# A change to a kernel

A Trainium2 kernel in raw Bass. Each change is traced through the code before it is run; then its result is given, and at the end why.

## The inputs

The reference program's inputs, by name, type and shape:

~~~text
L0_attn_x: float32 [8, 512, 128]
L0_attn_Wq: float32 [128, 128]
L0_attn_bq: float32 [128]
L0_attn_Wdown: float32 [128, 32]
L0_attn_bdown: float32 [32]
L0_attn_Wup: float32 [32, 256]
L0_attn_bup: float32 [256]
L0_attn_Wout: float32 [128, 128]
L0_attn_bout: float32 [128]
L0_ffn_ln1_weight: float32 [128]
L0_ffn_ln1_bias: float32 [128]
L0_ffn_ln2_weight: float32 [128]
L0_ffn_ln2_bias: float32 [128]
L0_ffn_qkv_weight: float32 [192, 128]
L0_ffn_proj_weight: float32 [128, 128]
L0_ffn_router_weight: float32 [128, 8]
L0_ffn_moe_w1: float32 [8, 128, 256]
L0_ffn_moe_w2: float32 [8, 256, 128]
~~~

## The kernel

This version passes the check below. Parts that the changes do not touch are left out, as marked.

~~~python
from contextlib import ExitStack
import numpy as np
import concourse.bass as bass
from concourse import mybir
F32 = mybir.dt.float32
BF16 = mybir.dt.bfloat16
U32 = mybir.dt.uint32
ALU = mybir.AluOpType
ACT = mybir.ActivationFunctionType
AX_X = mybir.AxisListType.X
P = 128
S, T, D = 8, 512, 128
TT = T // P
NT = S * TT
H, HD = 16, 8
LAT = 32
G, QH = 4, 4
GW = (QH + 2) * HD
QKV = G * GW
E, FF, TOPK = 8, 256, 2
FH = FF // P
CAP = int(np.ceil(S * T * TOPK / E * 1.25))
CT = CAP // P
SLOTS = E * CAP
HALVES = NT * E // P
# ... lines 26 to 46 stand in the diff
    expert_d = nc.dram_tensor("expert_rows", (SLOTS + TOPK * CAP, D), F32, kind="Internal").ap()
    with ExitStack() as ctx:
        def sb(name, shape, dt=F32):
            return ctx.enter_context(nc.sbuf_tensor(name, shape, dt))
# ... lines 51 to 54 left out
        def room(of, at, *shape):
            n = int(np.prod(shape))
            names = [f"a{k}" for k in range(len(shape))]
            return of[:, at:at + n].rearrange(f"p ({' '.join(names)}) -> p {' '.join(names)}", **dict(zip(names, shape)))
        first = dict(identf=identf, ln1w=ln1w, wqkv=wqkv, ln1b=ln1b, wrouter=wrouter, ln2w=ln2w)
# ... lines 60 to 65 left out
        C = {n: sb("c_" + n, sizes[n], BF16 if n in ("tri", "allones", "earlier") else F32) for n in [*first, *later]}
# ... lines 67 to 76 left out
        xr = room(rows_all, 0, S, TT, D)
        qkv_h = sb("qkv_h", [P, 3, S, TT * D])
        q_all, k_all, v_all = (qkv_h[:, i] for i in range(3))
        prod = sb("prod", [P, 6 * H * H * HD])
        prodA, prodB, prodC = (room(prod, i * 2 * H * H * HD, 2, H * H * HD) for i in range(3))
        zeros = room(prodC[:, 1, :], 0, 1, ROW)
        score = sb("score", [P, 2, TT * H * H])
        hmax = sb("hmax", [P, 2, TT * H])
        hsum = sb("hsum", [P, 2, TT * H])
        stat = sb("stat", [P, NT, 6])
        rows_of = "mean spread dev dev_z inv inv_z off off_z dif sq ratio mean2 dev2 inv2 off2".split()
# ... lines 88 to 95 stand in the diff
        less0, only0 = room(flat, 7168, P), room(flat, 7296, P)
        wqkv_s, router_s = room(flat, 7424, QKV), room(flat, 7616, E)
        spread2, spread2b, wprojT = room(flat, 7680, P), room(flat, 7808, P), room(flat, 7936, P)
        rlog = room(flat, 8064, NT, E)
        rtmp = room(flat, 8320, NT, E)
# ... lines 101 to 108 left out
        prodB_C = room(prod, 2 * H * H * HD, 4, H * H * HD)
        value_buf = [prodB_C[:, a, :] for a in range(TT)]
        UNIT = S * (S + 1) // 2 * QH * HD
        def from_key(kind, par, t):
            at = (t * S - t * (t - 1) // 2) * QH * HD
# ... lines 114 to 134 left out
        banks = ps("banks", [P, 8 * T])
        bank = [banks[:, i * T:(i + 1) * T] for i in range(8)]
        smax = bank[VALUE_BANK][:, S * G * HD:S * G * HD + 2 * S * QH].rearrange("p (l m) -> p l m", l=2)
        names = """first_in consts_in filled folds_made scaled_made wz_ready wz_kept lat_ready lat_kept wx_ready wx_kept
            router_made turned_w_kept router_ready router_kept wpx_kept
            moments spread_done dev_done off_done zb_done zb_part xn_done turned turn_kept piece_ready piece_kept ratio_done
# ... lines 141 to 149 stand in the diff
        moe_in = [sem(f"moe_in{i}") for i in range(S)]
        xe_in = [sem(f"xe_in{i}") for i in range(2 * 3)]
        block = ctx.enter_context(nc.Block())
        def wait_past(eng, name, count):
            if count > 0:
                eng.wait_ge(W[name] if isinstance(name, str) else name, count)
# ... lines 156 to 158 left out
        PARTS = 3 + 3 * FH + 3
# ... lines 160 to 167 left out
        def piece_bank(k):
            if k < S:
                return (PIECE_BANK, SUM_BANK)[k % 2]
            return PIECE_BANK + (k % 2 if k >= PIECES.index(("px", 2, 0)) else 0)
        def bank_free(k):
            return max([i + 1 for i in range(k) if piece_bank(i) == piece_bank(k)], default=0)
        def block_key(h, par, t):
# ... lines 175 to 193 stand in the diff
        def pv_product(eng, s, a):
            p = score[:, s % 2, a * H * H:(a + 1) * H * H].rearrange("p (h g) -> p h g", g=H)
            v = v_all[:, s, a * D:(a + 1) * D]
            if head_outside(s):
                return eng.tensor_tensor(value_buf[a].rearrange("p (h g d) -> p h g d", g=H, h=H),
# ... lines 199 to 204 left out
        def _(sp):
            def load_x(h):
                sp.dma_start(xn_all[:, h], x.rearrange("s (a p) d -> p a s d", p=P)[:, h]).then_inc(x_in[h], 16)
            load_x(0)
            for n, src in first.items():
                sp.dma_start(C[n][:], src).then_inc(W["first_in"], 16)
            for h in range(1, TT):
                load_x(h)
            for n, src in later.items():
                sp.dma_start(C[n][:], src).then_inc(W["consts_in"], 16)
            sp.wait_ge(W["zero_done"], 1)
            for k in range(CT):
                sp.dma_start(slots_d[k * E * P:(k + 1) * E * P, :].rearrange("(p a) d -> p a d", p=P),
                             zeros.broadcast_to([P, E, ROW])).then_inc(W["zero_out"], 16)
            for s in range(S):
                sp.dma_start(expert_d[1 + s * E * P:1 + (s + 1) * E * P, :].rearrange("(p a) d -> p a d", p=P),
                             zeros[:, :, 0:D].broadcast_to([P, E, D])).then_inc(W["zero_rows"], 16)
            def load_weights(e):
                sp.dma_start(w1_sb[:, e % 2], w1[e]).then_inc(w_in[e % 2], 16)
                sp.dma_start(w2_sb[:, e % 2], w2[e].rearrange("(f p) d -> p f d", p=P)).then_inc(w_in[e % 2], 16)
# ... lines 225 to 230 left out
            sp.wait_ge(W["index_done"], 1)
            sp.wait_ge(W["scattered"], 16 * NT * TOPK)
            sp.wait_ge(W["piece_ready"], len(PIECES))
            load_rows(0)
            load_rows(1)
            sp.dma_start(xr, x.rearrange("s (a p) d -> p (s a) d", p=P).rearrange("p (s a) d -> p s a d", a=TT)).then_inc(W["tail_in"], 16)
            for e in range(E - 2):
                sp.wait_ge(W["part_kept"], PARTS * e + 3)
                sp.wait_ge(W["told"], e + 1)
                load_rows(e + 2)
                sp.wait_ge(W["part_ready"], PARTS * (e + 1))
                load_weights(e + 2)
            for par in range(2):
                sp.wait_ge(ye_out[par], 16 * CT * (E // 2))
            for s in range(S):
# ... lines 246 to 252 stand in the diff
        @block.vector
        def _(dve):
            V = nc.vector
# ... lines 256 to 274 left out
            def spreads(h, end, mean, dev, done):
# ... lines 276 to 283 left out
                V.scalar_tensor_tensor(dev, dif, float(D // 4), sq, ALU.mult, ALU.add).then_inc(W[done], 1)
            def scales(h, end, nth):
                dve.wait_ge(W["dev_done"], nth)
                at = rows_of.index("inv")
# ... lines 288 to 292 left out
            def twice_normed(h):
                for s in range(S // 2, S):
                    i = V.tensor_scalar(zb[:, h % 2, s, 1:], xn_all[:, h, s, 1:], mrow("mean", h)[:, s:s + 1], mrow("inv_z", h)[:, s:s + 1],
                                        ALU.subtract, ALU.mult)
                i.then_inc(W["zb_done"], 1)
            def normed(h):
                dve.wait_ge(W["zb_part"], h + 1)
                dve.wait_ge(W["zb_done"], h + 1)
                for s in range(S):
                    i = V.tensor_scalar(xn_all[:, h, s, :], xn_all[:, h, s, :], mrow("mean", h)[:, s:s + 1], mrow("inv", h)[:, s:s + 1],
                                        ALU.subtract, ALU.mult)
                i.then_inc(W["xn_done"], 1)
            def fold():
                dve.wait_ge(W["first_in"], n_first)
                V.tensor_scalar(keep[:], C["identf"][:, 0:1], -1.0, 1.0, ALU.mult, ALU.add)
                V.tensor_copy(only0[:, 0:1], C["ln1b"][:])
                V.tensor_scalar(less0, C["identf"][:], C["identf"][:, 0:1], None, ALU.subtract).then_inc(W["folds_made"], 1)
# ... lines 310 to 351 left out
            def keep_unit(u):
# ... lines 353 to 357 left out
                for l in range(2):
                    at = (2 * par + l) * QH * HD
# ... lines 360 to 391 left out
            def choices(h, end, nth):
# ... lines 393 to 400 left out
                for k in range(TOPK):
                    hot = by_token(onehot[:, k], h, end)
                    top = mrow("dif" if k == 0 else "sq", h, end)
# ... lines 404 to 437 left out
            V.tensor_tensor(tmp1[:], mrow("sq", 0, TT), mrow("dif", 0, TT), ALU.subtract).then_inc(W["diff_done"], 1)
# ... lines 439 to 443 left out
            gates = gate[:].rearrange("p k (a s) -> p k a s", s=S)
# ... lines 445 to 456 left out
            step(V.scalar_tensor_tensor(placed[:, 0, 0:TOPK * NT // E].rearrange("p n e -> p (n e)").rearrange("p (k n) -> p k n", k=TOPK), dump, 1.0, other[:], ALU.add, ALU.mult))
            behind = placed[:, 0, 0:TOPK * NT // E].rearrange("p n e -> p (n e)").rearrange("p (k n) -> p k n", k=TOPK)
            V.scalar_tensor_tensor(scatter_at[:], slot[:], -1.0, behind, ALU.add, ALU.add).then_inc(W["index_done"], 1)
            def own(ins):
# ... lines 461 to 504 stand in the diff
                V.tensor_tensor(k_all[:, s].rearrange("p (m d) -> p m d", d=HD), src.rearrange("p (m d) -> p m d", d=HD),
                                hsum[:, s % 2].unsqueeze(2).broadcast_to([P, TT * H, HD]), ALU.mult).then_inc(W["ao_done"], 1)
            def gated(s):
# ... lines 508 to 514 stand in the diff
            dve.wait_ge(W["zero_rows"], 16 * S)
            pairs(0, 0)
            pairs(0, 1)
            for s in range(S):
# ... lines 519 to 538 stand in the diff
            def turn(kind, h, g, src):
                k, dst = turn_of(kind, h, g)
                wait_past(pe, "turn_kept", k - 2)
# ... lines 542 to 545 left out
            pe.wait_ge(W["filled"], 2)
            pe.wait_ge(W["folds_made"], 1)
            pe.wait_ge(W["scaled_made"], 1)
# ... lines 549 to 568 stand in the diff
            M.matmul(bank[6][:, 0:D], less0, C["wq"][:], start=True, stop=False)
            M.matmul(bank[6][:, 0:D], C["identf"][0:1, :], C["bq"][:], start=False, stop=True)
            pe.wait_ge(W["lat_kept"], 1)
            M.matmul(bank[6][:, D:2 * D], m33[:], C["wupk"][:], start=True, stop=True)
            M.matmul(bank[6][:, 2 * D:3 * D], m33[:], C["wupv"][:], start=True, stop=True).then_inc(W["wx_ready"], 1)
# ... lines 574 to 577 left out
            M.matmul(bank[7][:, 2 * E:3 * E], wprojT, router_s, start=True, stop=True).then_inc(W["router_ready"], 1)
            def turn_normed(h):
                pe.wait_ge(W["xn_done"], h + 1)
                for g in range(2):
                    turn("x", h, g, xn_all[:, h])
            def value_sums(u):
                par = u % 2
                pe.wait_ge(W["piece_kept"], S)
                pe.wait_ge(W["pv_prod"], u + 1)
                wait_past(pe, "unit_kept", u)
                total = bank[SUM_BANK].rearrange("p (l m d) -> p l m d", l=2, d=HD)
                for t in range(S):
                    i = M.matmul(total[:, :, t * QH:, :], C["identf"][:], from_key(1, par, t).rearrange("p l (m d) -> p l m d", d=HD),
                                 start=(t == 0), stop=(t == S - 1))
                i.then_inc(W["pv_ready"], 1)
            def turn_block(h):
                pe.wait_ge(W["unit_kept"], 2 * h + 2)
                for g in range(2):
                    turn("b", h, g, block_out[:, h % 2])
            def project_block(h):
                if h == 0:
                    pe.wait_ge(W["wpx_kept"], 1)
                    pe.wait_ge(W["wx_kept"], 1)
                wait_past(pe, "proj_read", h)
                wait_past(pe, "h1_done", h)
                for b, lo, hi in PROJ_GROUPS:
                    pe.wait_ge(W["turn_kept"], turn_of("b", h, 0 if hi <= TT else 1)[0])
                    for s in range(lo, hi):
                        i = M.matmul(bank[b][:, (s - lo) * PQ:(s - lo + 1) * PQ], bT[:, s * P:(s + 1) * P], wpx, start=True, stop=True)
                    i.then_inc(W["proj_ready"], 1)
            def project_heads(s):
                pe.wait_ge(W["wx_kept"], 1)
                pe.wait_ge(W["turn_kept"], turn_of("x", TT - 1, s // TT)[0])
# ... lines 611 to 631 stand in the diff
            for h in range(HALVES):
                i = M.matmul(bank[1][:, h * P:(h + 1) * P], mask[:, h * P:(h + 1) * P], C["allones"][:], start=True, stop=True)
            i.then_inc(W["tot_ready"], 1)
            M.matmul(bank[0][:, 0:NT * E], C["tri"][:], mask, start=True, stop=False)
# ... lines 636 to 640 left out
            def expert(e):
                par = e % 2
                def free(k):
                    if PARTS * e + k >= BANKS:
                        pe.wait_ge(W["part_kept"], PARTS * e + k - BANKS + 1)
                    return bank[k % BANKS]
                for q in range(3):
                    dst = free(q)
# ... lines 649 to 653 left out
                for f in range(FH):
                    for m, (at, n) in enumerate(chunks):
                        dst = free(3 + 3 * f + m)
                        pe.wait_ge(W["part_kept"], PARTS * e + m + 1)
                        M.matmul(dst[:, 0:n], w1_sb[:, par, f * P:(f + 1) * P], xeT[:, at:at + n],
                                 start=True, stop=True).then_inc(W["part_ready"], 1)
                for q in range(3):
                    dst = free(3 + 3 * FH + q)
                    pe.wait_ge(W["part_kept"], PARTS * e + 3 + 3 * (FH - 1) + q + 1)
                    for a in range(4 * q, min(4 * q + 4, CT)):
                        for f in range(FH):
# ... lines 665 to 685 stand in the diff
                wait_past(pe, "attn_done", s)
                for a in range(TT):
                    i = M.transpose(bank[OUT_BANK][:, a * P:(a + 1) * P], k_all[:, s, a * D:(a + 1) * D], C["identf"][:])
                i.then_inc(W["ao_ready"], 1)
                pe.wait_ge(W["aoT_done"], s + 1)
                M.matmul(bank[OUT_BANK].rearrange("p (a d) -> p a d", a=TT), C["ones1"][:], C["bout"][:].unsqueeze(1).broadcast_to([1, TT, D]), start=True, stop=False)
                for a in range(TT):
                    i = M.matmul(bank[OUT_BANK][:, a * D:(a + 1) * D], aoT[:, a * P:(a + 1) * P], C["wout"][:], start=False, stop=(a == TT - 1))
                i.then_inc(W["attn_ready"], 1)
            def tail_sum(s):
                wait_past(pe, "silu_done", s - BANKS + 1)
                dst = bank[s % BANKS].rearrange("p (a d) -> p a d", a=TT)
                M.matmul(dst, C["identf"][:], xn_all[:, :, s, :], start=True, stop=False)
                pe.wait_ge(moe_in[s], 16)
                for k in range(TOPK):
                    i = M.matmul(dst, C["identf"][:], yg[:, s, :, k, :], start=False, stop=(k == TOPK - 1))
                i.then_inc(W["tail_sum"], 1)
# ... lines 703 to 741 stand in the diff
            A = nc.scalar
            def twice_normed(h):
                act.wait_ge(W["off_done"], min(h, 1) + 1)
                if h >= 2:
                    act.wait_ge(W["turned"], turn_of("z", h - 2, 1)[0])
                for s in range(S // 2 if h < 2 else S):
                    i = A.activation(zb[:, h % 2, s, 1:], xn_all[:, h, s, 1:], ACT.Identity, bias=mrow("off_z", h)[:, s:s + 1], scale=mrow("inv_z", h)[:, s:s + 1])
                i.then_inc(W["zb_part"], 1)
            def normed(h):
                act.wait_ge(W["zb_part"], h + 1)
                wait_past(act, "zb_done", min(h + 1, 2))
                for s in range(S):
                    i = A.activation(xn_all[:, h, s, :], xn_all[:, h, s, :], ACT.Identity, bias=mrow("off", h)[:, s:s + 1], scale=mrow("inv", h)[:, s:s + 1])
                i.then_inc(W["xn_done"], 1)
            def keep_turned(kind, h, g, dst):
                k, src = turn_of(kind, h, g)
                act.wait_ge(W["turned"], k)
                A.copy(dst[:, g * T:(g + 1) * T], src[:]).then_inc(W["turn_kept"], 1)
            def keep_z(h):
                if h >= 2:
                    act.wait_ge(W["piece_ready"], piece_of("qkv", h - 2, 0)[0])
                for g in range(2):
                    keep_turned("z", h, g, zT[:, h % 2])
            def keep_qkv(h, pieces):
                for j in pieces:
                    k, src = piece_of("qkv", h, j)
                    act.wait_ge(W["piece_ready"], k)
                    two = src[:, 0:2 * ZQ].rearrange("p (a c) -> p a c", a=2)
                    A.copy(block_q[:, h, :, 2 * j:2 * j + 2, :].rearrange("p g a c -> p a g c"), two[:, :, 0:D].rearrange("p a (g c) -> p a g c", g=G))
                    A.copy(block_kv[:, h, 2 * j:2 * j + 2, :], two[:, :, D:]).then_inc(W["piece_kept"], 1)
            def keep_normed(h):
                for g in range(2):
                    k, src = turn_of("x", h, g)
                    act.wait_ge(W["turned"], k)
                    A.activation(v_all[:, g * TT:(g + 1) * TT, h * D:(h + 1) * D], src[:].rearrange("p (s d) -> p s d", s=TT), ACT.Identity,
                                 bias=C["identf"][:, 0:1], scale=keep[:]).then_inc(W["turn_kept"], 1)
            def keep_block(h):
                wait_past(act, "proj_ready", 3 * h)
                for g in range(2):
                    keep_turned("b", h, g, bT)
            def keep_heads(s):
                for a in range(TT):
                    k, src = piece_of("px", s, a)
# ... lines 785 to 791 stand in the diff
                        i = A.copy(qkv_h[:, :, s, at], three)
                    i.then_inc(W["piece_kept"], 1)
            def place_values(h):
                act.wait_ge(W["piece_kept"], piece_of("qkv", h, 0)[0])
                wait_past(act, "pv_prod", 2 * h)
                A.copy(bank[VALUE_BANK][:, 0:S * G * HD].rearrange("p (s g d) -> p s g d", s=S, g=G),
                       block_kv[:, h, :, 0:QKV - D].rearrange("p s (g w) -> p s g w", g=G)[:, :, :, HD:]).then_inc(W["v_placed"], 1)
            def exponentials_of_unit(u):
                act.wait_ge(W["s_diff"], u + 1)
                A.activation(sc2[u % 2], sc2[u % 2], ACT.Exp, scale=SCALE).then_inc(W["s_exp"], 1)
# ... lines 802 to 804 left out
            def rows_of_slots(h):
                act.wait_ge(W["off2_done"], 1 if h < TT - 1 else 2)
                act.wait_ge(W["qk_prod"], 2 * TT * S)
                for s in range(S):
                    i = A.activation(z2x[:, h, s, 2:2 + D], xn_all[:, h, s, :], ACT.Identity, bias=mrow("off2", h)[:, s:s + 1], scale=mrow("inv2", h)[:, s:s + 1])
                i.then_inc(W["z2_done"], 1)
# ... lines 811 to 818 left out
            A.activation(router_s, C["wrouter"][:], ACT.Copy, scale=C["ln2w"][:]).then_inc(W["scaled_made"], 1)
# ... lines 820 to 823 left out
            A.copy(wz[:, QKV:], bank[5][:, QKV:ZQ]).then_inc(W["wz_kept"], 1)
            keep_z(0)
            keep_qkv(0, (3, 2))
            first_roots(1, TT, 2)
            keep_qkv(0, (1, 0))
# ... lines 829 to 844 stand in the diff
            A.copy(m33[0:LAT, 0:1], C["bdown"][:]).then_inc(W["lat_kept"], 1)
            A.activation(spread2, C["identf"][:], ACT.Identity, bias=C["ln2w"][:], scale=0.0)
            A.activation(spread2b, C["identf"][:], ACT.Identity, bias=C["ln2b"][:], scale=0.0).then_inc(W["router_made"], 1)
            A.copy(wprojT, bank[5][:, D:2 * D]).then_inc(W["turned_w_kept"], 1)
# ... lines 849 to 875 stand in the diff
            rows_of_slots(1)
            second_roots(TT - 1, TT, 2)
            act.wait_ge(W["tot_ready"], 1)
# ... lines 879 to 886 stand in the diff
            def expert(e):
                par = e % 2
                wait_past(act, "part_ready", PARTS * e)
                for m, (at, n) in enumerate(chunks):
                    act.wait_ge(W["part_ready"], PARTS * e + m + 1)
                    A.activation(xeT[:, at:at + n], bank[m % BANKS][:, 0:n], ACT.Identity, bias=C["ln2b"][:], scale=C["ln2w"][:]).then_inc(W["part_kept"], 1)
                for f in range(FH):
                    for m, (at, n) in enumerate(chunks):
                        k = 3 + 3 * f + m
                        act.wait_ge(W["part_ready"], PARTS * e + k + 1)
                        A.activation(hT[:, f, at:at + n], bank[k % BANKS][:, 0:n], ACT.Gelu_apprx_tanh).then_inc(W["part_kept"], 1)
                act.wait_ge(W["gate_known"], e + 1)
                wait_past(act, ye_out[par], 16 * CT * (e // 2))
                for q in range(3):
                    k = 3 + 3 * FH + q
                    act.wait_ge(W["part_ready"], PARTS * e + k + 1)
                    for a in range(4 * q, min(4 * q + 4, CT)):
                        i = A.activation(ye[:, par, a, :], bank[k % BANKS][:, (a % 4) * D:(a % 4 + 1) * D], ACT.Copy, scale=gate_e[:, par, a:a + 1])
                    i.then_inc(W["part_kept"], 1)
            def keep_attention(s):
                act.wait_ge(W["ao_ready"], s + 1)
                wait_past(act, "attn_ready", s)
                A.copy(aoT[:], bank[OUT_BANK]).then_inc(W["aoT_done"], 1)
                act.wait_ge(W["attn_ready"], s + 1)
                A.copy(q_all[:, s, :], bank[OUT_BANK]).then_inc(W["attn_done"], 1)
            def gates(s):
# ... lines 913 to 944 stand in the diff
            Q = nc.gpsimd
            def key_products(u):
                h, par = u // 2, u % 2
                wait_past(pool, "qk_score", u - 1)
                q = block_q[:, h, 2 * par:2 * par + 2].rearrange("p l s (q d) -> p l (s q) d", d=HD)
                for t in reversed(range(S)):
                    pool.wait_ge(W["piece_kept"], piece_of("qkv", h, t // 2)[0])
                    Q.tensor_tensor(from_key(0, par, t).rearrange("p l (m d) -> p l m d", d=HD), q[:, :, t * QH:],
                                    block_key(h, par, t).unsqueeze(2).broadcast_to([P, 2, (S - t) * QH, HD]), ALU.mult).then_inc(W["qk_prod"], 1)
# ... lines 954 to 964 left out
            def read_slots(e):
# ... lines 966 to 968 left out
                wait_past(pool, "part_kept", PARTS * (e - 1))
                wait_past(pool, ye_out[par], 16 * CT * (e // 2))
                Q.tensor_tensor(gate_e[:, par], xe[:, par, :, 0], xe[:, par, :, ROW - 2], ALU.add).then_inc(W["gate_known"], 1)
                Q.tensor_tensor(to_e[:, par], xe[:, par, :, 1], xe[:, par, :, ROW - 1], ALU.add).then_inc(W["told"], 1)
                pool.wait_ge(W["told"], e + 1)
                Q.tensor_scalar(none_e[:, par], to_e[:, par], 0.0, None, ALU.is_equal).then_inc(W["to_known"], 1)
                pool.wait_ge(W["to_known"], 4 * e + 1)
                Q.tensor_tensor(none_e[:, par], none_e[:, par], C["dump"][:, par * NT:par * NT + CT], ALU.mult).then_inc(W["to_known"], 1)
                pool.wait_ge(W["to_known"], 4 * e + 2)
                Q.tensor_tensor(to_e[:, par], to_e[:, par], none_e[:, par], ALU.add).then_inc(W["to_known"], 1)
                pool.wait_ge(W["to_known"], 4 * e + 3)
                Q.tensor_copy(to_at[:, par], to_e[:, par]).then_inc(W["to_known"], 1)
                pool.wait_ge(W["to_known"], 4 * e + 4)
            pool.wait_ge(W["zero_rows"], 16 * S)
            for e in range(E):
                read_slots(e)
                for a in range(CT):
                    if a % 4 == 0:
# ... lines 987 to 992 stand in the diff
    import concourse.bacc as bacc
    import ml_dtypes
    from concourse.bass_utils import run_bass_kernel_spmd
    wup = np.concatenate([np.asarray(L0_attn_Wup), np.asarray(L0_attn_bup)[None]]).reshape(LAT + 1, H, 2, HD)
    col = lambda v: np.asarray(v).reshape(-1, 1)
    own = np.ascontiguousarray
# ... lines 999 to 1003 left out
    arrays = dict(
# ... lines 1005 to 1011 left out
        identf=np.eye(P, dtype=np.float32), ones1=np.ones((1, P), np.float32),
# ... lines 1013 to 1025 left out
~~~

## The check

Each version is built for the chip and then run in the instruction-level simulator with its race detector on. The run must end, and the outputs must be finite and agree with the reference within bounds. A version can fail by a data race, a semaphore race, a deadlock, NaN or inf, wrong values, a read of memory that it has not written, or a refusal by the build. The simulator fills memory that was never written with NaN and refuses most reads of bytes that still belong to an earlier tile.

## Change 1, to the kernel above

~~~diff
--- before.py
+++ after.py
@@ -26,21 +26,20 @@
 EPS = 1e-5
 SCALE = float(1.0 / np.sqrt(np.float32(HD)))
 NEG = -3.0e38
-TURNS = [("z", h, g) for h in range(TT) for g in range(2)]
-TURNS += [(kind, h, g) for kind, h in (("x", 0), ("x", 1), ("b", 0), ("x", 2), ("x", 3), ("b", 1), ("b", 2), ("b", 3)) for g in range(2)]
+TURNS = [(kind, int(h), g) for kind, h in ("z0", "z1", "z2", "x0", "z3", "b0", "x1", "b1", "x2", "x3", "b2", "b3") for g in range(2)]
 PIECES = [("qkv", h, j) for h in range(TT) for j in reversed(range(S // 2))] + [("px", s, a) for s in range(S) for a in range(TT)]
-PX_AFTER = {3: 0, 5: 1}
 PIECE_BANK, VALUE_BANK, SUM_BANK = 2, 3, 4
 PROJ_GROUPS = [(5, 0, 3), (6, 3, 6), (7, 6, 8)]
 PQ = D + E
 ZQ = QKV + E
-PE_QK = [(0, 0), (1, 0), (2, 0), (6, 0), (6, 1), (7, 0), (7, 1)]
-PE_PV = [0, 1, 2, 5, 6, 7]
+PE_PV = [0, 1, 2, 6]
 BANKS = 4
-SCORE_BANK, HEAD_BANK, OUT_BANK = 4, 6, 7
+HEAD_BANK, OUT_BANK = 6, 7
 ROW = D + 4
 FIRST, SECOND = slice(0, D + 2), slice(2, ROW)
-EXPONENTIAL_AFTER = {1: 4, 4: 5}
+EXPONENTIAL_AFTER = {0: 3, 2: 4, 5: 5}
+OUT_AFTER = {0: 1, 1: 2, 4: 3, 6: 4}
+POOL_GATES = S - 2
 def build(nc, x, wq, bq, wdown, bdown, wupk, wupv, wout, bout, ln1w, ln1b, ln2w, ln2b,
           wqkv, wproj, wrouter, w1, w2, cos, sin, identf, ones1, tri, allones, rev8, ebase, dump, earlier, out):
     slots_d = nc.dram_tensor("slot_rows", (SLOTS + S * T * TOPK, ROW), F32, kind="Internal").ap()
@@ -88,8 +87,8 @@
         mom = sb("mom", [P, len(rows_of), NT])
         flat = sb("flat", [P, 8 * CAP])
         zb = room(flat, 0, 2, S, D)
-        wx = room(flat, 0, 7, D)
-        wpx = room(flat, 896, PQ)
+        wx = room(flat, 0, 4, D)
+        wpx = room(flat, 512, PQ)
         zT = room(flat, 2048, 2, S * P)
         bT = room(flat, 4096, S * P)
         block_out = room(flat, 5120, 2, S, D)
@@ -141,9 +140,9 @@
             qk_prod qk_score s_max s_diff s_exp s_sum s_rsum v_placed pv_prod pv_ready unit_kept
             proj_ready h1_done proj_read spread2_done dev2_done off2_done z2_done row_of_logits
             route diff_done route_exp mask_done tot_ready tot_kept pos_ready index_done zero_done zero_out zero_rows scattered
-            own qk_pair qk_summed row_diff row_exp pv_made pv_summed ao_done ao_ready aoT_done attn_ready attn_done
+            own row_diff row_exp pv_made pv_summed ao_done ao_ready aoT_done attn_ready attn_done
             part_ready part_kept told gate_known to_known
-            tail_in tail_sum silu_done gate_done res_done""".split()
+            tail_in tail_sum silu_done gate_done res_done pool_gate pool_res""".split()
         W = {n: sem(n) for n in names}
         x_in = [sem(f"x_in{i}") for i in range(TT)]
         w_in, ye_out, y_out = ([sem(f"{n}{i}") for i in range(2)] for n in ("w_in", "ye_out", "y_out"))
@@ -175,19 +174,12 @@
             return block_kv[:, h, t, 2 * par * 2 * HD:2 * (par + 1) * 2 * HD].rearrange("p (l w) -> p l w", l=2)[:, :, 0:HD]
         def block_value(h, par, t):
             return block_kv[:, h, t, 2 * par * 2 * HD:2 * (par + 1) * 2 * HD].rearrange("p (l w) -> p l w", l=2)[:, :, HD:]
-        def head_inside(s, a):
-            return (s, a // 2) in PE_QK
         def head_outside(s):
             return s in PE_PV
-        def columns(s, a):
-            return {(True, True): (0, True), (True, False): (1, False),
-                    (False, False): (3, True), (False, True): (4, False)}[head_inside(s, a), head_outside(s)]
+        def columns(s):
+            return (1, False) if head_outside(s) else (0, True)
         def qk_product(eng, dst, s, a):
             at = slice(a * D, (a + 1) * D)
-            if head_inside(s, a):
-                return eng.tensor_tensor(dst.rearrange("p (d h g) -> p d h g", h=H, g=H),
-                                         q_all[:, s, at].rearrange("p (d h) -> p d h", d=HD).unsqueeze(3).broadcast_to([P, HD, H, H]),
-                                         k_all[:, s, at].rearrange("p (d g) -> p d g", d=HD).unsqueeze(2).broadcast_to([P, HD, H, H]), ALU.mult)
             return eng.tensor_tensor(dst.rearrange("p (h g d) -> p h g d", h=H, g=H),
                                      q_all[:, s, at].rearrange("p (h d) -> p h d", d=HD).unsqueeze(2).broadcast_to([P, H, H, HD]),
                                      k_all[:, s, at].rearrange("p (g d) -> p g d", d=HD).unsqueeze(1).broadcast_to([P, H, H, HD]), ALU.mult)
@@ -246,7 +238,10 @@
                 sp.dma_start(yg[:, s].rearrange("p a k d -> p a (k d)"),
                              expert_d[1 + s * T * TOPK:1 + (s + 1) * T * TOPK, :].rearrange("(a p k) d -> p a (k d)", p=P, k=TOPK)).then_inc(moe_in[s], 16)
             for s in range(S):
-                sp.wait_ge(W["res_done"], s + 1)
+                if s < POOL_GATES:
+                    sp.wait_ge(W["pool_res"], s + 1)
+                else:
+                    sp.wait_ge(W["res_done"], s - POOL_GATES + 1)
                 sp.dma_start(out[s].rearrange("(a p) d -> p a d", p=P), xr[:, s]).then_inc(y_out[s % 2], 16)
             for par in range(2):
                 sp.wait_ge(y_out[par], 16 * (S // 2))
@@ -461,44 +456,32 @@
                 link("own", ins)
             def pairs(s, p):
                 dve.wait_ge(W["piece_kept"], piece_of("px", s, 2 * p + 1)[0])
-                wait_past(dve, "qk_summed", len([i for i in PE_QK if i < (s, p)]))
                 wait_past(dve, "own", count["own"])
                 for i in range(2):
                     m = qk_product(V, prodA[:, i, :], s, 2 * p + i)
-                if (s, p) in PE_QK:
-                    m.then_inc(W["qk_pair"], 1)
-                    return
                 own(m)
                 own(V.tensor_reduce(score[:, s % 2, 2 * p * H * H:2 * (p + 1) * H * H], prodA.rearrange("p l (m d) -> p (l m) d", d=HD), AX_X, ALU.add))
             rows = lambda v: v.rearrange("p (m g) -> p m g", g=H)
             def differences(s):
-                kinds = [(s, p) in PE_QK for p in range(2)]
-                for lo, hi in ([(0, 2)] if kinds[0] == kinds[1] else [(0, 1), (1, 2)]):
-                    src, top = score[:, s % 2], hmax[:, s % 2, lo * 2 * H:hi * 2 * H]
-                    if kinds[lo]:
-                        dve.wait_ge(W["qk_summed"], PE_QK.index((s, hi - 1)) + 1)
-                        src = banks[:, SCORE_BANK * T:(SCORE_BANK + 2) * T]
-                    src = rows(src[:, lo * T:hi * T])
-                    own(V.tensor_reduce(top, src, AX_X, ALU.max))
-                    i = V.tensor_tensor(rows(score[:, s % 2, lo * T:hi * T]), src, top.unsqueeze(2).broadcast_to([P, (hi - lo) * 2 * H, H]), ALU.subtract)
-                i.then_inc(W["row_diff"], 1)
+                src = rows(score[:, s % 2])
+                own(V.tensor_reduce(hmax[:, s % 2], src, AX_X, ALU.max))
+                V.tensor_tensor(src, src, hmax[:, s % 2].unsqueeze(2).broadcast_to([P, TT * H, H]), ALU.subtract).then_inc(W["row_diff"], 1)
             def totals(s):
                 dve.wait_ge(W["row_exp"], s + 1)
                 own(V.tensor_reduce(hsum[:, s % 2], rows(score[:, s % 2]), AX_X, ALU.add))
                 own(V.reciprocal(hsum[:, s % 2], hsum[:, s % 2]))
             def values(s, p):
-                wait_past(dve, "pv_summed", len([i for i in PE_PV if i < s]))
+                wait_past(dve, "pv_summed", max([2 * n + p + 1 for n, i in enumerate(PE_PV) if i < s], default=0))
                 for a in (2 * p, 2 * p + 1):
                     m = pv_product(V, s, a)
                 if s in PE_PV:
-                    if p:
-                        m.then_inc(W["pv_made"], 1)
+                    m.then_inc(W["pv_made"], 1)
                     return
                 own(m)
                 own(V.tensor_reduce(k_all[:, s, 2 * p * D:2 * (p + 1) * D], prodB_C[:, 2 * p:2 * p + 2].rearrange("p l (m g) -> p (l m) g", g=H), AX_X, ALU.add))
             def normalize(s):
                 if s in PE_PV:
-                    dve.wait_ge(W["pv_summed"], PE_PV.index(s) + 1)
+                    dve.wait_ge(W["pv_summed"], 2 * PE_PV.index(s) + 2)
                     src = bank[HEAD_BANK]
                 else:
                     src = k_all[:, s]
@@ -508,7 +491,7 @@
                 dve.wait_ge(W["silu_done"], s + 1)
                 dve.wait_ge(W["attn_done"], s + 1)
                 V.tensor_tensor(v_all[:, s, :], v_all[:, s, :], q_all[:, s, :], ALU.mult).then_inc(W["gate_done"], 1)
-                dve.wait_ge(W["gate_done"], s + 1)
+                dve.wait_ge(W["gate_done"], s - POOL_GATES + 1)
                 dve.wait_ge(W["tail_in"], 16)
                 V.tensor_tensor(xr[:, s], xr[:, s], v_all[:, s, :].rearrange("p (a d) -> p a d", a=TT), ALU.add).then_inc(W["res_done"], 1)
             dve.wait_ge(W["zero_out"], 16 * CT)
@@ -519,20 +502,16 @@
                 differences(s)
                 if s + 1 < S:
                     pairs(s + 1, 0)
-                totals(s)
-                values(s, 0)
-                if s + 1 < S:
                     pairs(s + 1, 1)
                 if s - 1 in PE_PV:
                     normalize(s - 1)
+                totals(s)
+                values(s, 0)
                 values(s, 1)
                 if s not in PE_PV:
                     normalize(s)
-            for s in range(S - 2):
+            for s in range(POOL_GATES, S):
                 gated(s)
-            normalize(S - 1)
-            gated(S - 2)
-            gated(S - 1)
         @block.tensor
         def _(pe):
             M = nc.tensor
@@ -549,20 +528,26 @@
             M.matmul(bank[5][:, 0:QKV], less0, wqkv_s, start=True, stop=False)
             M.matmul(bank[5][:, 0:QKV], only0, C["wqkv"][:], start=False, stop=True)
             M.matmul(bank[5][:, QKV:ZQ], less0, router_s, start=True, stop=True).then_inc(W["wz_ready"], 1)
-            for h in range(TT):
+            def turn_twice_normed(h):
                 pe.wait_ge(W["zb_part"], h + 1)
                 pe.wait_ge(W["zb_done"], min(h + 1, 2))
                 for g in range(2):
                     turn("z", h, g, zb[:, h % 2])
-                if h == 0:
-                    pe.wait_ge(W["wz_kept"], 1)
-                for j in reversed(range(S // 2)):
+            def project_rows(h, pieces):
+                for j in pieces:
                     k, dst = piece_of("qkv", h, j)
                     pe.wait_ge(W["turn_kept"], turn_of("z", h, j // 2)[0])
                     wait_past(pe, "piece_kept", bank_free(k - 1))
                     for i in range(2):
                         m = M.matmul(dst[:, i * ZQ:(i + 1) * ZQ], zT[:, h % 2, (2 * j + i) * P:(2 * j + i + 1) * P], wz[:], start=True, stop=True)
                     m.then_inc(W["piece_ready"], 1)
+            turn_twice_normed(0)
+            pe.wait_ge(W["wz_kept"], 1)
+            project_rows(0, (3, 2, 1, 0))
+            turn_twice_normed(1)
+            project_rows(1, (3, 2, 1, 0))
+            turn_twice_normed(2)
+            project_rows(2, (3, 2))
             pe.wait_ge(W["consts_in"], n_consts)
             M.matmul(bank[5][0:LAT, 0:D], C["wdown"][:], less0, start=True, stop=True)
             M.transpose(bank[5][:, D:2 * D], C["wproj"][:], C["identf"][:]).then_inc(W["lat_ready"], 1)
@@ -611,21 +596,33 @@
                 for a in range(TT):
                     k, dst = piece_of("px", s, a)
                     wait_past(pe, "piece_kept", bank_free(k - 1))
-                    first = columns(s, a)[0]
+                    first = columns(s)[0]
                     M.matmul(dst[:, 0:3 * D], v_all[:, s, a * D:(a + 1) * D], wx[:, first:first + 3, :].rearrange("p b d -> p (b d)"),
                              start=True, stop=True).then_inc(W["piece_ready"], 1)
-            for u in range(2 * TT):
-                if u >= 2 and u % 2 == 0:
-                    turn_block(u // 2 - 1)
-                value_sums(u)
-                if u >= 2 and u % 2 == 0:
-                    project_block(u // 2 - 1)
-                if u < TT:
-                    turn_normed(u)
-                if u in PX_AFTER:
-                    project_heads(PX_AFTER[u])
-            turn_block(TT - 1)
-            project_block(TT - 1)
+            value_sums(0)
+            project_rows(2, (1, 0))
+            value_sums(1)
+            turn_normed(0)
+            turn_twice_normed(3)
+            turn_block(0)
+            value_sums(2)
+            project_block(0)
+            project_rows(3, (3, 2))
+            value_sums(3)
+            project_rows(3, (1, 0))
+            turn_normed(1)
+            turn_block(1)
+            value_sums(4)
+            project_block(1)
+            turn_normed(2)
+            value_sums(5)
+            turn_normed(3)
+            turn_block(2)
+            value_sums(6)
+            project_block(2)
+            value_sums(7)
+            turn_block(3)
+            project_block(3)
             pe.wait_ge(W["mask_done"], 2)
             pe.wait_ge(W["turn_kept"], len(TURNS))
             mask = mask16[:].rearrange("p n e -> p (n e)")
@@ -665,21 +662,13 @@
                             i = M.matmul(dst[:, (a % 4) * P:(a % 4 + 1) * P], hT[:, f, a * P:(a + 1) * P],
                                          w2_sb[:, par, f, :], start=(f == 0), stop=(f == FH - 1))
                     i.then_inc(W["part_ready"], 1)
-            def sum_scores(s, p):
-                n = PE_QK.index((s, p))
-                wait_past(pe, "row_diff", max([i + 1 for i, q in PE_QK[:n] if q == p], default=0))
-                pe.wait_ge(W["qk_pair"], n + 1)
-                for d in range(HD):
-                    i = M.matmul(bank[SCORE_BANK + p].rearrange("p (a m) -> p a m", a=2), C["identf"][:], prodA[:, :, d * H * H:(d + 1) * H * H],
-                                 start=(d == 0), stop=(d == HD - 1))
-                i.then_inc(W["qk_summed"], 1)
-            def sum_values(s):
+            def sum_values(s, p):
                 n = PE_PV.index(s)
-                pe.wait_ge(W["pv_made"], n + 1)
+                pe.wait_ge(W["pv_made"], 2 * n + p + 1)
                 wait_past(pe, "ao_done", PE_PV[n - 1] + 1 if n else 0)
                 for g in range(H):
-                    i = M.matmul(bank[HEAD_BANK].rearrange("p (a h d) -> p a h d", a=TT, h=H), C["identf"][:],
-                                 prodB_C.rearrange("p a (h g d) -> p g a h d", g=H, h=H)[:, g], start=(g == 0), stop=(g == H - 1))
+                    i = M.matmul(bank[HEAD_BANK][:, 2 * p * D:2 * (p + 1) * D].rearrange("p (a h d) -> p a h d", a=2, h=H), C["identf"][:],
+                                 prodB_C[:, 2 * p:2 * p + 2].rearrange("p a (h g d) -> p g a h d", g=H, h=H)[:, g], start=(g == 0), stop=(g == H - 1))
                 i.then_inc(W["pv_summed"], 1)
             def attention_out(s):
                 pe.wait_ge(W["ao_done"], s + 1)
@@ -703,39 +692,33 @@
             pe.wait_ge(W["h1_done"], TT)
             pe.wait_ge(W["proj_read"], TT)
             pe.wait_ge(W["unit_kept"], 2 * TT)
-            sum_scores(0, 0)
-            project_heads(2)
-            sum_scores(1, 0)
-            for s in range(2):
-                sum_values(s)
-                if s == 0:
-                    sum_scores(2, 0)
-                project_heads(s + 3)
-                attention_out(s)
-            sum_values(2)
-            for s in range(5, S):
+            for s in range(S):
                 project_heads(s)
-            attention_out(2)
+            sum_values(0, 0)
+            sum_values(0, 1)
+            attention_out(0)
+            sum_values(1, 0)
+            sum_values(1, 1)
             pe.wait_ge(W["index_done"], 1)
             pe.wait_ge(W["piece_kept"], len(PIECES))
             for e in range(E):
                 expert(e)
-            attention_out(3)
-            sum_scores(6, 0)
-            sum_scores(6, 1)
-            attention_out(4)
-            sum_values(5)
-            sum_scores(7, 0)
-            sum_scores(7, 1)
+                if e in OUT_AFTER:
+                    attention_out(OUT_AFTER[e])
+                if e == 0:
+                    sum_values(2, 0)
+                    sum_values(2, 1)
+            pe.wait_ge(W["part_kept"], PARTS * E)
+            for s in range(4):
+                tail_sum(s)
             attention_out(5)
-            sum_values(6)
-            pe.wait_ge(W["part_kept"], PARTS * E)
-            for s in range(S - 2):
+            for p in range(2 if 6 in PE_PV else 0):
+                sum_values(6, p)
+            for s in range(4, POOL_GATES):
                 tail_sum(s)
-            sum_values(7)
             attention_out(6)
             attention_out(7)
-            for s in range(S - 2, S):
+            for s in range(POOL_GATES, S):
                 tail_sum(s)
         @block.scalar
         def _(act):
@@ -785,7 +768,7 @@
                     act.wait_ge(W["piece_ready"], k)
                     at = slice(a * D, (a + 1) * D)
                     three = src[:, 0:3 * D].rearrange("p (b d) -> p b d", d=D)
-                    if columns(s, a)[1]:
+                    if columns(s)[1]:
                         A.copy(qkv_h[:, 0:2, s, at], three[:, 1:3])
                         i = A.copy(qkv_h[:, 2, s, at], three[:, 0])
                     else:
@@ -829,16 +812,13 @@
             place_values(0)
             twice_normed(1)
             keep_z(1)
+            exponentials_of_unit(0)
+            keep_qkv(1, (3, 2))
             twice_normed(2)
-            keep_qkv(1, (3, 2, 1, 0))
-            exponentials_of_unit(0)
-            normed(1)
+            keep_qkv(1, (1, 0))
             keep_z(2)
-            twice_normed(3)
-            keep_qkv(2, (3, 2, 1, 0))
             exponentials_of_unit(1)
-            keep_z(3)
-            keep_qkv(3, (3, 2, 1, 0))
+            keep_qkv(2, (3, 2))
             act.wait_ge(W["consts_in"], n_consts)
             act.wait_ge(W["lat_ready"], 1)
             A.copy(m33[0:LAT, 1:], bank[5][0:LAT, 1:D])
@@ -849,27 +829,36 @@
             A.copy(wpx[:, 0:D], C["wproj"][:])
             act.wait_ge(W["wx_ready"], 1)
             three = bank[6][:, 0:3 * D].rearrange("p (b d) -> p b d", d=D)
-            A.copy(wx[:, 4:6, :], three[:, 0:2])
-            A.copy(wx[:, 1:3, :].rearrange("p b (d h) -> p b d h", d=HD), three[:, 0:2].rearrange("p b (h d) -> p b d h", d=HD))
-            A.copy(wx[:, 3, :], three[:, 2])
-            A.copy(wx[:, 0, :].rearrange("p (g d) -> p g d", d=HD), three[:, 2].rearrange("p (d g) -> p g d", d=HD))
-            A.copy(wx[:, 6, :].rearrange("p (g d) -> p g d", d=HD), three[:, 2].rearrange("p (d g) -> p g d", d=HD)).then_inc(W["wx_kept"], 1)
+            A.copy(wx[:, 1:3, :], three[:, 0:2])
+            A.copy(wx[:, 0, :], three[:, 2])
+            A.copy(wx[:, 3, :].rearrange("p (g d) -> p g d", d=HD), three[:, 2].rearrange("p (d g) -> p g d", d=HD)).then_inc(W["wx_kept"], 1)
             act.wait_ge(W["router_ready"], 1)
             A.copy(router[:], bank[7][:, 0:2 * E]).then_inc(W["router_kept"], 1)
             A.copy(wpx[:, D:], bank[7][:, 2 * E:3 * E]).then_inc(W["wpx_kept"], 1)
-            for u in range(2 * TT):
-                if 2 <= u + 1 < 2 * TT:
-                    exponentials_of_unit(u + 1)
-                if u >= 2 and u % 2 == 0:
-                    keep_block(u // 2 - 1)
-                if u < TT:
-                    keep_normed(u)
-                if u in (0, 1):
-                    normed(u + 2)
-                if u % 2 == 1 and u + 1 < 2 * TT:
-                    place_values((u + 1) // 2)
-                if u in PX_AFTER:
-                    keep_heads(PX_AFTER[u])
+            exponentials_of_unit(2)
+            keep_qkv(2, (1, 0))
+            place_values(1)
+            twice_normed(3)
+            keep_normed(0)
+            exponentials_of_unit(3)
+            keep_z(3)
+            keep_block(0)
+            normed(1)
+            keep_qkv(3, (3, 2))
+            exponentials_of_unit(4)
+            place_values(2)
+            keep_qkv(3, (1, 0))
+            keep_normed(1)
+            normed(2)
+            exponentials_of_unit(5)
+            keep_block(1)
+            keep_normed(2)
+            normed(3)
+            exponentials_of_unit(6)
+            place_values(3)
+            keep_normed(3)
+            exponentials_of_unit(7)
+            keep_block(2)
             second_roots(0, TT - 1, 1)
             keep_block(TT - 1)
             rows_of_slots(0)
@@ -879,8 +868,6 @@
             A.copy(tot16[:], bank[1][:, 0:NT * E]).then_inc(W["tot_kept"], 1)
             act.wait_ge(W["diff_done"], 1)
             A.activation(gate[:, 1, :], tmp1[:], ACT.Exp).then_inc(W["route_exp"], 1)
-            rows_of_slots(2)
-            rows_of_slots(3)
             def exponentials(s):
                 act.wait_ge(W["row_diff"], s + 1)
                 A.activation(score[:, s % 2, :], score[:, s % 2, :], ACT.Exp, scale=SCALE).then_inc(W["row_exp"], 1)
@@ -913,32 +900,34 @@
                 act.wait_ge(W["tail_sum"], s + 1)
                 act.wait_ge(W["ao_done"], s + 1)
                 A.activation(v_all[:, s, :], bank[s % BANKS], ACT.Silu).then_inc(W["silu_done"], 1)
+            keep_heads(0)
+            rows_of_slots(2)
+            keep_heads(1)
+            rows_of_slots(3)
+            keep_heads(2)
+            keep_heads(3)
             exponentials(0)
-            keep_heads(2)
+            for s in range(4, S):
+                keep_heads(s)
             exponentials(1)
-            keep_heads(3)
             keep_attention(0)
             exponentials(2)
-            keep_heads(4)
-            keep_attention(1)
-            exponentials(3)
-            for s in range(5, S):
-                keep_heads(s)
-            keep_attention(2)
             for e in range(E):
                 expert(e)
+                if e in OUT_AFTER:
+                    keep_attention(OUT_AFTER[e])
                 if e in EXPONENTIAL_AFTER:
                     exponentials(EXPONENTIAL_AFTER[e])
-            keep_attention(3)
             exponentials(6)
-            keep_attention(4)
+            for s in range(4):
+                gates(s)
+            keep_attention(5)
             exponentials(7)
-            keep_attention(5)
-            for s in range(S - 2):
+            for s in range(4, POOL_GATES):
                 gates(s)
             keep_attention(6)
             keep_attention(7)
-            for s in range(S - 2, S):
+            for s in range(POOL_GATES, S):
                 gates(s)
         @block.gpsimd
         def _(pool):
@@ -987,6 +976,13 @@
                         pool.wait_ge(W["part_kept"], PARTS * e + 3 + 3 * FH + a // 4 + 1)
                     Q.indirect_dma_start(expert_d, bass.IndirectOffsetOnAxis(ap=to_at[:, e % 2, a:a + 1], axis=0),
                                          ye[:, e % 2, a, :], None).then_inc(ye_out[e % 2], 16)
+            pool.wait_ge(W["tail_in"], 16)
+            for s in range(POOL_GATES):
+                pool.wait_ge(W["silu_done"], s + 1)
+                pool.wait_ge(W["attn_done"], s + 1)
+                Q.tensor_tensor(v_all[:, s, :], v_all[:, s, :], q_all[:, s, :], ALU.mult).then_inc(W["pool_gate"], 1)
+                pool.wait_ge(W["pool_gate"], s + 1)
+                Q.tensor_tensor(xr[:, s], xr[:, s], v_all[:, s, :].rearrange("p (a d) -> p a d", a=TT), ALU.add).then_inc(W["pool_res"], 1)
 def kernel(L0_attn_x, L0_attn_Wq, L0_attn_bq, L0_attn_Wdown, L0_attn_bdown, L0_attn_Wup, L0_attn_bup, L0_attn_Wout,
            L0_attn_bout, L0_ffn_ln1_weight, L0_ffn_ln1_bias, L0_ffn_ln2_weight, L0_ffn_ln2_bias, L0_ffn_qkv_weight,
            L0_ffn_proj_weight, L0_ffn_router_weight, L0_ffn_moe_w1, L0_ffn_moe_w2):
~~~

### Trace

1. The diff, in order.
 - TURNS is reordered, PE_QK and PX_AFTER go, PE_PV becomes [0,1,2,6], and OUT_AFTER and POOL_GATES=6 appear.
 - `wx` shrinks to 4 blocks at flat 0, and `wpx` moves to 512.
 - Semaphores `qk_pair` and `qk_summed` go; `pool_gate` and `pool_res` come.
 - `columns` and `qk_product` are simplified; SP output waits are split.
 - DVE: `pairs`, `differences`, `values`, `normalize`, `gated` and the main loop change.
 - PE: rows and turns are interleaved, `sum_values` is halved (bank 6), and experts are interleaved with `attention_out`.
 - ACT is reordered to match, and wx copies are reduced. Pool gains gates for s=0..5.

2. TURNS against the two queues. PE turns z0 z1 z2, x0 z3 b0, x1 b1, x2 x3, b2 b3. ACT keeps z0 z1 z2, x0 z3 b0, x1 b1, x2 x3 b2 b3. Both equal the list, so the single `turn_kept` count keeps its meaning.

3. PIECES. PE projects qkv h=0, 1, 2 (3,2), then 2 (1,0), 3 (3,2), 3 (1,0), then px 0..7. ACT keeps the same sequence. Zero-based pieces 0..7 alternate banks 2/4. Pieces 8..23 use bank 2, and from 24 banks 2/3 alternate. Bank 4 sums start after `piece_kept >= 8`. Bank 3 is entered by px only after `unit_kept >= 8`. Both are closed.

4. Does early `wx` trample zb? `zb` is 0..2047, with parity 0 at 0..1023. `wx` is 0..511 and `wpx` 512..647. They are written after ACT's `keep_z(2)`, which waits for both z2 turns. z3 uses parity 1, 1024..2047. The former end at 1032 would have crossed; 648 does not.

5. Does z3 overwrite live data? `twice_normed(3)` waits for turned z1. `keep_z(3)` writes zT parity 1 after `piece_ready` of ("qkv",1,0). `project_rows(2,(1,0))` reads parity 0, which no later keep touches.

6. `xn_done` has two incrementers, DVE `normed(0)` and ACT `normed(1..3)`. Could ACT satisfy PE's first wait? ACT `normed(1)` follows `keep_normed(0)`, which needs x0 turned, which needs the wait for 1 already passed. `normed(2)` follows `keep_normed(1)`, and `normed(3)` follows `keep_normed(2)`. The counts are unambiguous. The x turn for each h also precedes `project_block(h)` on PE.

7. Early-unit progress. PE's piece 11 needs `piece_kept >= 11`, given by ACT's `keep_qkv(2,(1,0))` after `exponentials_of_unit(2)`. Unit 2 needs h=1 pieces, kept earlier, and `value_sums(0)` lies before this point on PE. A cycle would need DVE to demand unit 1's sum before the difference of unit 2; the DVE unit loop is left out. Similarly, `keep_normed(2)` before exponential 6 needs PE past `project_block(1)`, hence `h1_done >= 1`. The DVE position of that read is also left out. Printed lines show no cycle.

8. Middle trip: z3 needs x0 kept, and `keep_normed(0)` precedes exponential 3. `turn_block(0)` needs `unit_kept` 2. `value_sums(2)` needs `pv_prod` 3, whose values were placed by `place_values(1)`. Then pieces 12 and 13 are made and kept before exponential 4. The final unit has exponential 7 before `keep_block(2)`, whose turn requires unit 5's result.

9. Weight columns. Outside heads take wx 1..3 = q, k, v reordered to (g d). Inside heads take 0..2 = v, q, k. Copies fill 1:3 from q and k, 0 from plain v, and 3 from reordered v. `keep_heads` moves three[1:3] to q,k and three[0] to v in the second case. The layout agrees with the retained q·k product.

10. `sum_values` halves. Both use bank 6, columns 0..255 and 256..511. The second `start=True` clears written bits of the whole bank, not data, as the Trainium skill's PSUM page states. The first group is already stopped, and PE matmuls finish in order. Its data remain. DVE reads only after both increments: head 0 waits 2, head 6 waits 8. Re-use for head 6 waits `ao_done >= 3`.

11. Product buffers. `values(1,0)` waits pv_summed 1 and p=1 waits 2; s=3 waits 5 and 6; s=7 waits 7 and 8. PE waits pv_made 2n+p+1, and each half makes one increment. The two directions agree.

12. `differences` now covers score[s%2] whole. `pairs` completes both halves through `own`; the maximum is also under `own`. `totals` waits `row_exp`. `pairs(s+1)` uses the other parity, whose previous reader `values(s-1)` is earlier on DVE and is covered by the `own` wait in `differences(s)`.

13. Attention deadlock check, start. ACT exponentials 0 and 1 need differences 0 and 1. PE sums head 0, DVE normalizes it in loop 1, and ACT keeps attention 0. Head 1 is summed before expert 0. DVE loop 2 makes difference 2 before normalizing head 1, so ACT exponential 2 can run, and `attention_out(1)` follows expert 0.

14. Middle. PE sums head 2 after expert 0. Exponential 3 follows `keep_attention(1)`, so ao_done reaches 3 and 4. Exponentials 4 and 5 follow experts 2 and 5. Outputs 3 and 4 follow experts 4 and 6, needing ao_done 4 and 5, both available.

15. End. Tail sums 0..3 use banks 0..3 after all `part_kept`. Exponential 6 precedes gates 0..3, so `values(6)` can feed PE. Attention 5 is kept, then exponential 7 runs. tail_sum(4) waits silu_done 1; tail_sum(7) waits 4. Outputs 6 and 7 follow with ao_done 7 and 8. No engine waits on a later action.

16. Pool gates. Operands v_all, q_all and xr are SBUF, legal on Pool. For s=0 and s=5 the waits are silu_done/attn_done 1 and 6, pool_gate 1 and 6, plus tail_in 16. SP reads after pool_res s+1. DVE handles 6 and 7 with gate_done 1 and 2, matching SP's res_done. `gates(s)` overwrites v only after ao_done s+1. xr slices are disjoint.

17. Weighing. Every printed ordering closes. The riskiest new access is early `wx` over zb parity 0, closed by `keep_z(2)`'s wait on `turned` and the end at 648. The residual doubt is the unseen DVE unit order in step 7. The forecast is a pass.

Verdict before the run: it passes the check (chance of passing: 79 in 100).

### Result

The version passed the check. It also gave the right result on a Trainium2 chip.

## Why change 1 passed

A near version deadlocked:

~~~text
DeadlockException: Deadlock detected!
simulate(): machine quiescent with 31 timeline(s) still parked — deadlock:
  core 0 I-104: parked on SemWait { wait: SyncWait { sync_type: semaphore, id: 154, ant_name: Some("index_done"), wait_mode: sem_ge_imm, wait_value: Some(1), wait_reg: None }, receive_overhead_ns: 0 }
  core 0 I-1460: parked on SemWait { wait: SyncWait { sync_type: semaphore, id: 126, ant_name: Some("piece_kept"), wait_mode: sem_ge_imm, wait_value: Some(17), wait_reg: None }, receive_overhead_ns: 29 }
[cut]
~~~

From that version to this one:

~~~diff
--- before.py
+++ after.py
@@ -89,5 +89,5 @@
         zb = room(flat, 0, 2, S, D)
         wx = room(flat, 0, 4, D)
-        wpx = room(flat, 896, PQ)
+        wpx = room(flat, 512, PQ)
         zT = room(flat, 2048, 2, S * P)
         bT = room(flat, 4096, S * P)
@@ -624,6 +624,4 @@
             turn_block(3)
             project_block(3)
-            project_heads(0)
-            project_heads(1)
             pe.wait_ge(W["mask_done"], 2)
             pe.wait_ge(W["turn_kept"], len(TURNS))
@@ -695,5 +693,5 @@
             pe.wait_ge(W["proj_read"], TT)
             pe.wait_ge(W["unit_kept"], 2 * TT)
-            for s in range(2, S):
+            for s in range(S):
                 project_heads(s)
             sum_values(0, 0)
@@ -715,6 +713,6 @@
                 tail_sum(s)
             attention_out(5)
-            sum_values(6, 0)
-            sum_values(6, 1)
+            for p in range(2 if 6 in PE_PV else 0):
+                sum_values(6, p)
             for s in range(4, POOL_GATES):
                 tail_sum(s)
@@ -871,6 +869,4 @@
             act.wait_ge(W["diff_done"], 1)
             A.activation(gate[:, 1, :], tmp1[:], ACT.Exp).then_inc(W["route_exp"], 1)
-            rows_of_slots(2)
-            rows_of_slots(3)
             def exponentials(s):
                 act.wait_ge(W["row_diff"], s + 1)
@@ -906,5 +902,7 @@
                 A.activation(v_all[:, s, :], bank[s % BANKS], ACT.Silu).then_inc(W["silu_done"], 1)
             keep_heads(0)
+            rows_of_slots(2)
             keep_heads(1)
+            rows_of_slots(3)
             keep_heads(2)
             keep_heads(3)
~~~

The easiest place to break is where PE crosses from routing to the head projections. In the near version PE called `project_heads(0)` and `project_heads(1)` before the matmuls that raise `tot_ready`. Its second px piece has zero-based index 17 and uses bank 2, so `wait_past(pe, "piece_kept", bank_free(k - 1))` asks for 17. The message shows that value; I-1460 is likely this PE wait.

The count of 17 is reached when `keep_heads(0)` keeps the first px piece, zero-based index 16. ACT reaches that only after `act.wait_ge(W["tot_ready"], 1)`, and PE could raise `tot_ready` only after the parked projection. That is a cycle. The parked `index_done` wait is likely downstream of it.

In this version `for s in range(S): project_heads(s)` stands after the `tot_ready` matmuls, so ACT gets through routing to `keep_heads(0)`. The old kernel did project heads 0 and 1 early, but ACT kept them in its matching `if u in PX_AFTER` branch, before routing. The rule comes from the printed waits, and the message confirms it.

The near version also had `wpx` at 896. With PQ = 136 it ends at 1032, 8 columns into zb parity 1; `twice_normed(3)` later writes all of these but the first, since it writes `zb[:, h % 2, s, 1:]`. At 512 it ends at 648. Moving `rows_of_slots(2)` and `rows_of_slots(3)` does not remove the cycle.

The trace in hindsight. Step 4 closes the `wpx` placement with the right ends, 648 against 1032. Steps 10, 11 and 13 to 15 close the bank 6 halves and the attention chain. The trace never set `project_heads` against `tot_ready`, which is the point where the near version stopped; step 3 compared only the piece order and banks, and step 15's "No engine waits on a later action" did not trace it. Steps 7 and 8 leaned on DVE unit lines that are left out. The pass settles that their order makes no cycle in the simulator, and the chip run gave the right result as well.

To carry over. When projections move across a routing phase on one engine, check that the engine which frees their PSUM bank can reach its copy without first needing a semaphore that the projecting engine raises later.
